# Adaptive-layer-norm transformer block with attention and expert-choice mixture of experts

A Trainium2 kernel in Tile, and a series of changes to it. Each change is traced through the code, then its result is given.

The kernel first derives modulation and gate rows from `c`, then runs attention as one software pipeline over steps `g`, four steps to a unit of one batch, one head pair and half of the queries. In these steps TensorE forms score, projection and value products in PSUM, ScalarE copies and exponentiates, VectorE tracks and subtracts the row maximum, and GpSimd adds up denominators and normalises. Tasks registered with `at` load, normalise, project and route rows of this and other batches in the same steps; `tc.manual_schedule()` keeps the written order, and Tile supplies the waits and passes slots between tiles of one tag. A tail finishes the last batch in the PSUM pools left over from attention. A threshold search then picks 512 tokens per expert, and each expert gathers its rows, runs two matmul layers and adds its result to `out` by an accumulating scatter.

## The inputs

The reference program's inputs, by name, type and shape:

~~~text
L0_attn_inputs: float32 [8, 1024, 256]
L0_attn_w_qkv: float32 [16, 3, 256, 64]
L0_attn_w_o: float32 [1024, 256]
L0_ffn_router_w: float32 [256, 8]
L0_ffn_router_b: float32 [8]
L0_ffn_w1: float32 [8, 256, 1024]
L0_ffn_b1: float32 [8, 1024]
L0_ffn_w2: float32 [8, 1024, 256]
L0_ffn_b2: float32 [8, 256]
L0_c: float32 [8, 256]
L0_wmod: float32 [256, 1536]
~~~

## The kernel

This version passes the check below.

~~~python
from contextlib import ExitStack
import concourse.bass as bass
import concourse.tile as tile
from concourse import mybir
from concourse._compat import with_exitstack
from concourse.masks import make_identity, make_upper_triangular
F32 = mybir.dt.float32
BF16 = mybir.dt.bfloat16
I32 = mybir.dt.int32
AF = mybir.ActivationFunctionType
ALU = mybir.AluOpType
AX = mybir.AxisListType
PSUM = bass.MemoryType.PSUM
DRAM = bass.MemoryType.DRAM
P = 128
EPS = 1e-5
@with_exitstack
def adaln_block(
    ctx: ExitStack,
    tc: tile.TileContext,
    x: bass.AP,
    w_qkv: bass.AP,
    w_o: bass.AP,
    router_w: bass.AP,
    router_b: bass.AP,
    w1: bass.AP,
    b1: bass.AP,
    w2: bass.AP,
    b2: bass.AP,
    c: bass.AP,
    wmod: bass.AP,
    out: bass.AP,
):
    nc = tc.nc
    B, S, D = x.shape
    H, _, _, N = w_qkv.shape
    E, _, F = w1.shape
    K = 512
    KC = D // P
    NT = S // P
    NTT = B * NT
    NP = H // 2
    QB = 512
    FC = F // P
    KT = K // P
    ROW = D + E
    WIDE = ROW + D
    scale = 1.0 / N**0.5
    const = ctx.enter_context(tc.tile_pool(name="const", bufs=1))
    dram = ctx.enter_context(tc.tile_pool(name="dram", bufs=1, space=DRAM))
    ident = const.tile([P, P], F32, name="ident")
    make_identity(nc, ident)
    ones = const.tile([P, P], F32, name="ones")
    nc.gpsimd.memset(ones, 1.0)
    mhalf = const.tile([P, 1], F32, name="mhalf")
    nc.gpsimd.memset(mhalf, -0.5)
    rw = const.tile([P, KC, E], F32, name="rw")
    nc.sync.dma_start(rw, router_w.rearrange("(k p) e -> p k e", p=P))
    rb = const.tile([P, E], F32, name="rb")
    nc.sync.dma_start(rb, router_b.rearrange("(o e) -> o e", o=1).to_broadcast([P, E]))
    ident_b = const.tile([P, P], BF16, name="ident_b")
    nc.vector.tensor_copy(ident_b, ident)
    three = const.tile([P, P], BF16, name="three")
    nc.vector.memset(three, 0.0)
    for j in range(2):
        nc.vector.memset(three[j * N : j * N + 3, :], 1.0)
    b1_sb = const.tile([P, E, FC], F32, name="b1_sb")
    nc.sync.dma_start(b1_sb, b1.rearrange("e (f p) -> p e f", p=P))
    scores = const.tile([P, KT, E, NTT // KT], F32, name="scores")
    modT = const.tile([P, 2 * KC, B], F32, name="modT")
    steps_of = const.tile([P, 16, 4], I32, name="steps_of")
    nc.gpsimd.memset(steps_of, 0)
    nc.gpsimd.iota(steps_of[:, 14, :], pattern=[[1, 4]], base=0, channel_multiplier=0)
    for s in range(14):
        nc.vector.tensor_scalar(
            steps_of[:, s, :], steps_of[:, 14, :], 28 - 2 * s, None, op0=ALU.logical_shift_left
        )
    mod_d = dram.tile([B, 3 * D], F32, name="mod_d")
    gb_d = dram.tile([B, D], F32, name="gb_d")
    rows_d = dram.tile([B * S, WIDE], F32, name="rows_d")
    with tc.tile_pool(name="setup", bufs=1) as sp, tc.tile_pool(
        name="setup_ps", bufs=2, space=PSUM
    ) as spp:
        wm = sp.tile([P, KC, 6 * D], F32, name="wm")
        nc.sync.dma_start(wm, wmod.rearrange("(k p) m -> p k m", p=P))
        c_sb = sp.tile([B, D], F32, name="c_sb")
        nc.scalar.dma_start(c_sb, c)
        sig = sp.tile([B, D], F32, name="sig")
        nc.scalar.activation(sig, c_sb, AF.Exp, scale=-1.0)
        nc.vector.tensor_scalar_add(sig, sig, 1.0)
        nc.vector.reciprocal(sig, sig)
        silu = sp.tile([B, D], F32, name="silu")
        nc.vector.tensor_mul(silu, c_sb, sig)
        sT = sp.tile([P, KC, B], F32, name="sT")
        for k in range(KC):
            pt = spp.tile([P, B], F32, tag="small", name=f"pt{k}")
            nc.tensor.transpose(pt, silu[:, k * P : (k + 1) * P], ident[:B, :B])
            nc.vector.tensor_copy(sT[:, k, :], pt)
        for m in range(2 * KC):
            pm = spp.tile([P, B], F32, tag="small", name=f"pm{m}")
            for k in range(KC):
                nc.tensor.matmul(
                    pm, wm[:, k, m * P : (m + 1) * P], sT[:, k, :],
                    start=(k == 0), stop=(k == KC - 1),
                )
            nc.vector.tensor_scalar_add(modT[:, m, :], pm, 1.0 if m >= KC else 0.0)
        mrow = sp.tile([B, 4 * D], F32, name="mrow")
        for h in range(2):
            pr = spp.tile([B, 2 * D], F32, tag="row", name=f"pr{h}")
            for k in range(KC):
                nc.tensor.matmul(
                    pr, sT[:, k, :], wm[:, k, (2 + 2 * h) * D : (4 + 2 * h) * D],
                    start=(k == 0), stop=(k == KC - 1),
                )
            nc.vector.tensor_copy(mrow[:, 2 * h * D : (2 * h + 2) * D], pr)
        nc.vector.tensor_scalar_add(mrow[:, 2 * D : 3 * D], mrow[:, 2 * D : 3 * D], 1.0)
        for i in (0, 3):
            g = mrow[:, i * D : (i + 1) * D]
            sign = sp.tile([B, D], F32, name=f"sign{i}")
            nc.vector.tensor_scalar(sign, g, 0.0, 2.0, op0=ALU.is_ge, op1=ALU.mult)
            size = sp.tile([B, D], F32, name=f"size{i}")
            nc.vector.scalar_tensor_tensor(size, g, -1.0, g, op0=ALU.mult, op1=ALU.max)
            nc.vector.tensor_scalar_max(size, size, 0.25)
            nc.vector.scalar_tensor_tensor(g, sign, -1.0, size, op0=ALU.add, op1=ALU.mult)
        nc.sync.dma_start(mod_d, mrow[:, : 3 * D])
        nc.sync.dma_start(gb_d, mrow[:, 3 * D :])
    def rstd_of(pool, mv, n, name):
        ve = pool.tile([P, n], F32, tag="ve", name=f"ve_{name}")
        nc.gpsimd.tensor_scalar(ve, mv[:, :, 1], EPS, 1.0, op0=ALU.add, op1=ALU.mult)
        rs = pool.tile([P, n], F32, tag="rs", name=f"rs_{name}")
        nc.gpsimd.tensor_tensor(rs, ve, mhalf[:, :1].to_broadcast([P, n]), ALU.pow)
        return rs
    def stats_of(pool, src, n, name):
        mv = pool.tile([P, n, nc.vector.BN_AGGR_DIM], F32, tag="mv", name=f"mv_{name}")
        for i in range(n):
            st = pool.tile([P, nc.vector.BN_STATS_DIM], F32, tag="st", name=f"st_{name}_{i}")
            nc.vector.bn_stats(st, src[:, i, :])
            nc.vector.bn_aggr(mv[:, i, :], st)
        return mv
    NSU = B * NP * 2
    PB = 16
    QH = QB // 2
    LAG = 6
    attn = ExitStack()
    wp = attn.enter_context(tc.tile_pool(name="wts", bufs=1))
    work = attn.enter_context(tc.tile_pool(name="work", bufs=2))
    small = attn.enter_context(tc.tile_pool(name="small", bufs=4))
    ps_s = attn.enter_context(tc.tile_pool(name="ps_s", bufs=2, space=PSUM))
    ps_b = attn.enter_context(tc.tile_pool(name="ps_b", bufs=1, space=PSUM))
    ps_av = attn.enter_context(tc.tile_pool(name="ps_av", bufs=1, space=PSUM))
    ps_m = attn.enter_context(tc.tile_pool(name="ps_m", bufs=1, space=PSUM))
    wq = wp.tile([P, KC, 3, H, N], F32, name="wq")
    wo = wp.tile([P, NP, D], F32, name="wo")
    parts_of = [wp.tile([P, 4, 2, N], BF16, name=f"parts{i}") for i in range(2)]
    for t in parts_of:
        nc.vector.memset(t, 0.0)
    for a in (2, 1, 0):
        for k in range(KC):
            nc.scalar.dma_start(
                wq[:, k, a],
                w_qkv[:, a, k * P : (k + 1) * P, :].rearrange("h p n -> p h n"),
            )
    nc.scalar.dma_start(wo, w_o.rearrange("(i p) d -> p i d", p=P))
    hTs, mods, qks, vs, oTs = {}, {}, {}, {}, {}
    tops, turned, rows_of, less, probs, sums, avs = {}, {}, {}, {}, {}, {}, {}
    oT_d = [dram.tile([NP, P, S], F32, name=f"oT_d{b}") for b in range(B)]
    steps = {}
    def at(g, where, f, *args):
        steps.setdefault((g, where), []).append((f, args))
    def run(g, where):
        for f, args in steps.pop((g, where), ()):
            f(*args)
    ln_x = {}
    def ln_load(b, t):
        ln_x[b, t] = small.tile([P, 2, D], F32, tag="lnx", name=f"lnx{b}_{t}", bufs=2)
        nc.sync.dma_start(
            ln_x[b, t], x[b, 2 * t * P : (2 * t + 2) * P, :].rearrange("(i p) d -> p i d", p=P)
        )
    def ln_stats(b, t):
        ln_x[b, t] = ln_x[b, t], stats_of(small, ln_x[b, t], 2, f"a{b}_{t}")
    def ln_norm(b, t):
        xt, mv = ln_x[b, t]
        rs = rstd_of(small, mv, 2, f"a{b}_{t}")
        for i in range(2):
            nc.gpsimd.tensor_scalar(
                xt[:, i, :], xt[:, i, :], mv[:, i, 0:1], rs[:, i : i + 1],
                op0=ALU.subtract, op1=ALU.mult,
            )
    def ln_out(b, t):
        if t == 0:
            hTs[b] = work.tile([P, KC, S], F32, tag="hT", name=f"hT{b}")
        xt = ln_x.pop((b, t))[0]
        pt = ps_m.tile([P, KC, 2 * P], F32, tag="mm", name=f"ptx{b}_{t}")
        for k in range(KC):
            for i in range(2):
                for m in range(2):
                    c0 = k * P + m * N
                    nc.tensor.matmul(
                        pt[m * N : (m + 1) * N, k, i * P : (i + 1) * P],
                        xt[:, i, c0 : c0 + N], ident, start=True, stop=True,
                    )
        for k in range(KC):
            nc.vector.tensor_scalar(
                hTs[b][:, k, 2 * t * P : (2 * t + 2) * P], pt[:, k, :],
                modT[:, KC + k, b : b + 1], modT[:, k, b : b + 1],
                op0=ALU.mult, op1=ALU.add,
            )
    def ln_task(b, t, g):
        at(g - 4, "load", ln_load, b, t)
        at(g - 2, "post", ln_stats, b, t)
        at(g - 1, "pool", ln_norm, b, t)
        at(g, "m2", ln_out, b, t)
    def qk_task(b, p, i):
        a, half = (1, i) if i < 2 else (0, i - 2)
        if half == 0:
            qks[b, p, a] = work.tile([P, S], F32, tag="qk"[a], name=f"qk{a}_{b}_{p}")
        pq = ps_m.tile([P, 512], F32, tag="mm", name=f"pq{b}_{p}_{i}")
        sl = slice(half * 512, half * 512 + 512)
        for k in range(KC):
            for m in range(2):
                nc.tensor.matmul(
                    pq[m * N : (m + 1) * N, :], wq[:, k, a, 2 * p + m, :], hTs[b][:, k, sl],
                    start=(k == 0), stop=(k == KC - 1),
                )
        if a == 0:
            nc.scalar.mul(qks[b, p, a][:, sl], pq, scale)
        else:
            nc.scalar.copy(qks[b, p, a][:, sl], pq)
    def v_task(b, g, t):
        if t == 0:
            vs[b, g] = work.tile([P, NT, 4 * N], F32, tag="v", name=f"v{b}_{g}")
        pv = ps_m.tile([P, 2, 4 * N], F32, tag="mm", name=f"pv{b}_{g}_{t}")
        for i in range(2):
            for k in range(KC):
                for m in range(2):
                    t0 = (2 * t + i) * P + m * N
                    nc.tensor.matmul(
                        pv[m * N : (m + 1) * N, i, :], hTs[b][:, k, t0 : t0 + N],
                        wq[:, k, 2, 4 * g : 4 * g + 4, :],
                        start=(k == 0), stop=(k == KC - 1),
                    )
        nc.scalar.copy(vs[b, g][:, 2 * t : 2 * t + 2, :], pv)
    def unit(u):
        return u // (2 * NP), u // 2 % NP, u % 2
    def scores_mm(u, c):
        b, p, h = unit(u)
        qt, kt = qks[b, p, 0], qks[b, p, 1]
        ps = ps_s.tile([P, 2, QB], F32, tag="s", name=f"s{u}_{c}")
        for j in range(2):
            r = slice(j * N, (j + 1) * N)
            nc.tensor.matmul(
                ps[:, j, :], kt[r, c * P : (c + 1) * P], qt[r, h * QB : (h + 1) * QB],
                start=True, stop=True,
            )
        return ps
    def scores_out(u, c, ps):
        probs[u, c] = work.tile([P, 2, QB], F32, tag="p", name=f"p{u}_{c}", bufs=PB)
        nc.scalar.copy(probs[u, c], ps)
        if c == 0:
            return
        if c == 1:
            tops[u] = work.tile([P, 2, QB], F32, tag="top", name=f"top{u}", bufs=1)
        nc.vector.tensor_tensor(tops[u], probs[u, 0] if c == 1 else tops[u], ps, ALU.max)
    def max_turn(u):
        top = tops.pop(u)
        turned[u] = ps_s.tile([P, 8, P], F32, tag="s", name=f"tt{u}")
        for j in range(2):
            for t in range(4):
                nc.tensor.transpose(
                    turned[u][:, 4 * j + t, :], top[:, j, t * P : (t + 1) * P], ident
                )
    def split_max(u):
        nm = ps_m.tile([P, 2, 8], F32, tag="mm", name=f"nm{u}")
        nc.vector.tensor_reduce(nm[:, 0, :], turned.pop(u), AX.X, ALU.max, negate=True)
        part = [
            parts_of[u % 2][:, :, :, i].rearrange("p t j -> p j t") for i in range(3)
        ]
        whole, rest = (nm[:, i, :].rearrange("p (j t) -> p j t", j=2) for i in range(2))
        nc.vector.tensor_copy(part[0], whole)
        nc.vector.tensor_sub(rest, whole, part[0])
        nc.vector.tensor_copy(part[1], rest)
        nc.vector.tensor_sub(part[2], rest, part[1])
    def max_rows(u):
        pn = ps_m.tile([P, QB], BF16, tag="mm", name=f"pn{u}")
        for t in range(4):
            for j in range(2):
                nc.tensor.transpose(
                    pn[j * N : (j + 1) * N, t * P : (t + 1) * P],
                    parts_of[u % 2][:, t, j, :], ident_b,
                )
        rows_of[u] = work.tile([P, QB], BF16, tag="nr", name=f"nr{u}")
        nc.scalar.copy(rows_of[u], pn)
    def max_spread(u):
        less[u] = ps_b.tile([P, 2, QB], F32, tag="less", name=f"less{u}")
        rows = rows_of.pop(u)
        for j in range(2):
            r = slice(j * N, (j + 1) * N)
            nc.tensor.matmul(less[u][:, j, :], three[r, :], rows[r, :], start=True, stop=True)
    def subtract(u, c):
        nc.vector.tensor_tensor(probs[u, c], probs[u, c], less[u], ALU.add)
    def exp_of(u, c):
        nc.scalar.activation(probs[u, c], probs[u, c], AF.Exp)
    def values_mm(u, c):
        b, p, h = unit(u)
        if c == 0:
            avs[u] = ps_av.tile([P, QB], F32, tag="av", name=f"av{u}")
        v, pT = vs[b, p // 2], probs[u, c]
        for j in range(2):
            hh = 2 * (p % 2) + j
            nc.tensor.matmul(
                avs[u][j * N : (j + 1) * N, :], v[:, c, hh * N : (hh + 1) * N], pT[:, j, :],
                start=(c == 0), stop=(c == NT - 1),
            )
    def values_out(u):
        b, p, h = unit(u)
        if h == 0:
            oTs[b, p] = work.tile([P, S], F32, tag="oT", name=f"oT{b}_{p}", bufs=2)
        nc.scalar.copy(oTs[b, p][:, h * QB : (h + 1) * QB], avs.pop(u))
    def add_up(u, i):
        pts = [probs.pop((u, 2 * i + k)) for k in range(2)]
        if i == 0:
            sums[u] = work.tile([P, 2, QB], F32, tag="acc", name=f"acc{u}")
            nc.gpsimd.tensor_tensor(sums[u], pts[0], pts[1], ALU.add)
        else:
            for pt in pts:
                nc.gpsimd.tensor_tensor(sums[u], sums[u], pt, ALU.add)
    den_d, rden_d = {}, {}
    at_hand = {(B - 1, p): None for p in (NP - 2, NP - 1)}
    def den_out(u):
        pd = ps_m.tile([P, QH], F32, tag="mm", name=f"pd{u}")
        den_mm(pd, sums.pop(u))
        den_store(u, pd)
    def den_mm(pd, src, start=True, stop=True):
        for j in range(2):
            for i in range(2):
                r = (2 * j + i) * 32
                nc.tensor.matmul(
                    pd[r : r + 32, :], ones[:, :32], src[:, j, i * QH : (i + 1) * QH],
                    start=start, stop=stop, tile_position=(0, r),
                )
    def den_store(u, pd):
        b, p, h = unit(u)
        den = small.tile([P, QH], F32, tag="den", name=f"den{u}", bufs=2)
        nc.scalar.copy(den, pd)
        if h == 0:
            den_d[b, p] = dram.tile([2, S], F32, name=f"den_d{b}_{p}")
        nc.sync.dma_start(
            den_d[b, p][:, h * QB : (h + 1) * QB].rearrange("j (i q) -> j i q", i=2),
            den[::32, :],
        )
    dens = {}
    def den_load(b, p):
        dens[b, p] = small.tile([P, 2 * S // P], F32, tag="dq", name=f"dq{b}_{p}", bufs=2)
        nc.sync.dma_start(
            dens[b, p], den_d.pop((b, p)).rearrange("j s -> (j s)").rearrange("(p c) -> p c", p=P)
        )
    def den_inv(b, p):
        nc.vector.reciprocal(dens[b, p], dens[b, p])
        rd = dram.tile([2, S], F32, name=f"rden_d{b}_{p}")
        nc.sync.dma_start(
            rd.rearrange("j s -> (j s)").rearrange("(p c) -> p c", p=P), dens.pop((b, p))
        )
        rden_d[b, p] = rd
    def den_spread(b, p):
        dens[b, p] = work.tile([P, S], F32, tag="rb", name=f"rb{b}_{p}", bufs=1)
        rd = rden_d.pop((b, p))
        for j in range(2):
            nc.sync.dma_start(
                dens[b, p][j * N : (j + 1) * N, :], rd[j : j + 1, :].to_broadcast([N, S])
            )
    def den_mul(b, p):
        oT = oTs.pop((b, p))
        if (b, p) == (B - 1, NP - 1):
            nc.vector.tensor_mul(oT, oT, dens.pop((b, p)))
        else:
            nc.gpsimd.tensor_tensor(oT, oT, dens.pop((b, p)), ALU.mult)
        if (b, p) in at_hand:
            at_hand[b, p] = oT
        else:
            nc.sync.dma_start(oT_d[b][p], oT)
    o_x, o_h, o_t = {}, {}, {}
    def out_load(b, t):
        if t == 0:
            mods[b] = work.tile([P, 3, D], F32, tag="mod", name=f"mod{b}", bufs=1)
            nc.sync.dma_start(
                mods[b].rearrange("p m d -> p (m d)"),
                mod_d[b : b + 1, :].to_broadcast([P, 3 * D]),
            )
        o_x[b, t] = small.tile([P, 1, D], F32, tag="ox", name=f"ox{b}_{t}", bufs=3)
        nc.sync.dma_start(o_x[b, t][:, 0, :], x[b, t * P : (t + 1) * P, :])
        o_t[b, t] = work.tile([P, NP, P], F32, tag="ot", name=f"ot{b}_{t}")
        nc.sync.dma_start(
            o_t[b, t], oT_d[b][:, :, t * P : (t + 1) * P].rearrange("n p s -> p n s")
        )
    def out_proj(pool, b, t):
        n = f"{b}_{t}"
        po = pool.tile([P, D], F32, tag="mm", name=f"po{n}")
        ot = o_t.pop((b, t))
        for p in range(NP):
            for m in range(2):
                nc.tensor.matmul(
                    po[m * N : (m + 1) * N, :], ot[:, p, m * N : (m + 1) * N], wo[:, p, :],
                    start=(p == 0), stop=(p == NP - 1),
                )
        out_add(b, t, po)
    def out_add(b, t, po):
        n = f"{b}_{t}"
        x1 = o_x[b, t]
        tmp = small.tile([P, D], F32, tag="at", name=f"at{n}", bufs=2)
        nc.vector.tensor_mul(tmp, po, mods[b][:, 0, :])
        nc.vector.tensor_add(x1[:, 0, :], x1[:, 0, :], tmp)
        nc.sync.dma_start(out[b, t * P : (t + 1) * P, :], x1[:, 0, :])
        o_h[b, t] = stats_of(small, x1, 1, f"b{n}")
    def out_norm(b, t):
        n = f"{b}_{t}"
        mv = o_h[b, t]
        rs = rstd_of(small, mv, 1, f"b{n}")
        x1 = o_x.pop((b, t))[:, 0, :]
        row = small.tile([P, ROW], F32, tag="row", name=f"row{n}", bufs=6)
        h2 = row[:, :D]
        eng = nc.vector if b == B - 1 else nc.gpsimd
        eng.tensor_scalar(h2, x1, mv[:, 0, 0:1], rs, op0=ALU.subtract, op1=ALU.mult)
        nc.gpsimd.tensor_mul(h2, h2, mods[b][:, 2, :])
        nc.gpsimd.tensor_add(h2, h2, mods[b][:, 1, :])
        o_h[b, t] = row
    def out_turn(pool, b, t, tag="mm"):
        n = f"{b}_{t}"
        pt = pool.tile([P, 2, KC, P], F32, tag=tag, name=f"pth{n}")
        for i in range(2):
            h2 = o_h[b, t + i]
            for k in range(KC):
                for m in range(2):
                    c0 = k * P + m * N
                    nc.tensor.matmul(
                        pt[m * N : (m + 1) * N, i, k, :], h2[:, c0 : c0 + N], ident,
                        start=True, stop=True,
                    )
        h2T = small.tile([P, 2, KC, P], F32, tag="h2T", name=f"h2T{n}", bufs=1)
        nc.scalar.copy(h2T, pt)
        o_x[b, t] = h2T
    def out_route(pool, b, t, tag="mm"):
        n = f"{b}_{t}"
        h2T = o_x.pop((b, t))
        pl = pool.tile([P, 2, E], F32, tag=tag, name=f"pl{n}")
        for i in range(2):
            for k in range(KC):
                for m in range(2):
                    nc.tensor.matmul(
                        pl[m * N : (m + 1) * N, i, :], h2T[:, i, k, m * N : (m + 1) * N],
                        rw[:, k, :], start=(k == 0), stop=(k == KC - 1),
                    )
        lg = small.tile([P, 2, E], F32, tag="lg", name=f"lg{n}")
        nc.vector.tensor_add(lg, pl, rb.unsqueeze(1).to_broadcast([P, 2, E]))
        nm = small.tile([P, 2], F32, tag="rnm", name=f"rnm{n}")
        nc.vector.tensor_reduce(nm, lg, AX.X, ALU.max, negate=True)
        o_x[b, t] = lg, nm
    def out_exp(b, t):
        n = f"{b}_{t}"
        lg, nm = o_x[b, t]
        ex = small.tile([P, 2, E], F32, tag="ex", name=f"ex{n}")
        for i in range(2):
            nc.scalar.activation(ex[:, i, :], lg[:, i, :], AF.Exp, bias=nm[:, i : i + 1])
        o_x[b, t] = ex
    def out_score(b, t):
        n = f"{b}_{t}"
        ex = o_x.pop((b, t))
        den = small.tile([P, 2], F32, tag="rden2", name=f"rd{n}")
        nc.vector.tensor_reduce(den, ex, AX.X, ALU.add)
        nc.vector.reciprocal(den, den)
        for i in range(2):
            row = o_h[b, t + i]
            nc.vector.tensor_scalar_mul(row[:, D:], ex[:, i, :], den[:, i : i + 1])
    def out_store(b, t):
        tt = b * NT + t
        for i in range(2):
            row = o_h.pop((b, t + i))
            ct, ci = divmod(tt + i, KT)
            nc.gpsimd.tensor_copy(scores[:, ci, :, ct], row[:, D:])
            nc.sync.dma_start(rows_d[(tt + i) * P : (tt + i + 1) * P, :ROW], row)
    def gates(b):
        nc.sync.dma_start(
            rows_d[b * S : (b + 1) * S, ROW:], gb_d[b : b + 1, :].to_broadcast([S, D])
        )
    def last_load(t):
        b = B - 1
        o_t[b, t] = work.tile([P, NP - 2, P], F32, tag="p", name=f"ot{b}_{t}", bufs=PB)
        nc.sync.dma_start(
            o_t[b, t], oT_d[b][: NP - 2, :, t * P : (t + 1) * P].rearrange("n p s -> p n s")
        )
    taken = set()
    def free_slot(g):
        while g in taken or g % 4 == 0:
            g += 1
        taken.add(g)
        return g
    for t in range(NT // 2):
        ln_task(0, t, -23 + 3 * t)
    for b in range(B):
        for p in range(NP):
            P0 = 8 * (b * NP + p)
            for i, g in enumerate((-7, -6, -5, -2)):
                at(P0 + g, "m1", qk_task, b, p, i)
            if p % 2 == 0:
                for t, g in enumerate((-9, -3, -1, 5)):
                    at(P0 + g, "m1", v_task, b, p // 2, t)
            if (b, p) == (B - 1, NP - 1):
                continue
            at(P0 + 17, "load", den_load, b, p)
            at(P0 + 18, "post", den_inv, b, p)
            at(P0 + 19, "load", den_spread, b, p)
            at(P0 + 20, "pool", den_mul, b, p)
        if b + 1 < B:
            for t in range(NT):
                g = free_slot(64 * (b + 1) + 18 + 2 * t)
                at(g - 2, "load", out_load, b, t)
                at(g, "m2", out_proj, ps_m, b, t)
                at(g + 1, "pool", out_norm, b, t)
                if t % 2:
                    g = free_slot(g + 2)
                    at(g, "m2", out_turn, ps_m, b, t - 1)
                    g = free_slot(g + 1)
                    at(g, "m2", out_route, ps_m, b, t - 1)
                    at(g + 1, "post", out_exp, b, t - 1)
                    at(g + 2, "post", out_score, b, t - 1)
                    at(g + 3, "pool", out_store, b, t - 1)
            for t in range(NT // 2):
                ln_task(b + 1, t, free_slot(64 * b + (20 if b == 0 else 44) + 3 * t))
    for u in range(NSU):
        at(4 * u + 4, "m1", max_rows, u)
        if u < NSU - 1:
            at(4 * u + 12, "m2", den_out, u)
    for b in range(B):
        at(64 * b + 30, "load", gates, b)
    for t in range(NT):
        at(4 * NSU + (3 if t < NT // 2 else 4), "load", last_load, t)
    with tc.manual_schedule():
        g = -28
        while g < 4 * NSU + LAG or steps:
            u, gm = divmod(g, 4)
            run(g, "load")
            if gm == 0 and 0 < u <= NSU:
                split_max(u - 1)
            if gm == 1 and 0 < u <= NSU:
                max_spread(u - 1)
            u1, gm1 = divmod(g - LAG + 1, 4)
            late = [(u1, 2 * gm1 + i) for i in range(2) if 0 <= u1 < NSU]
            for uc in late:
                subtract(*uc)
            if 0 <= u < NSU:
                for c in (2 * gm, 2 * gm + 1):
                    scores_out(u, c, scores_mm(u, c))
            run(g, "m1")
            run(g, "post")
            for uc in late:
                exp_of(*uc)
            u1, gm1 = divmod(g - LAG, 4)
            if 0 <= u1 < NSU:
                for c in (2 * gm1, 2 * gm1 + 1):
                    values_mm(u1, c)
                    if u1 == NSU - 1:
                        if c == 0:
                            pd_last = ps_s.tile([P, QH], F32, tag="s", name="pd_last")
                        den_mm(pd_last, probs.pop((u1, c)), start=(c == 0), stop=(c == NT - 1))
                if gm1 == 3:
                    values_out(u1)
                if u1 < NSU - 1:
                    add_up(u1, gm1)
            run(g, "pool")
            run(g, "m2")
            if gm == 3 and 0 <= u < NSU:
                max_turn(u)
            g += 1
        b = B - 1
        den_store(NSU - 1, pd_last)
        den_load(b, NP - 1)
        den_inv(b, NP - 1)
        den_spread(b, NP - 1)
        mods[b] = work.tile([P, 3, D], F32, tag="mod", name=f"mod{b}", bufs=1)
        nc.sync.dma_start(
            mods[b].rearrange("p m d -> p (m d)"), mod_d[b : b + 1, :].to_broadcast([P, 3 * D])
        )
        for i in range(2):
            xs = work.tile([P, 4, D], F32, tag="p", name=f"xs{i}", bufs=PB)
            nc.sync.dma_start(
                xs, x[b, i * 4 * P : (i + 1) * 4 * P, :].rearrange("(t p) d -> p t d", p=P)
            )
            for t in range(4):
                o_x[b, 4 * i + t] = xs[:, t : t + 1, :]
        pos = []
        for pool, tag, n in (
            (ps_s, "s", 2), (ps_b, "less", 2), (ps_m, "mm", 1), (ps_av, "av", 1), (ps_s, "s", 2)
        ):
            po = pool.tile([P, n, 512], F32, tag=tag, name=f"po_last{len(pos)}")
            pos += [po[:, i, :D] for i in range(n)]
        def add_pair(t, p, src):
            for m in range(2):
                nc.tensor.matmul(
                    pos[t][m * N : (m + 1) * N, :], src[:, m * N : (m + 1) * N],
                    wo[:, p, :], start=(p == 0), stop=(p == NP - 1),
                )
        for t in range(NT):
            for p in range(NP - 1):
                if p < NP - 2:
                    add_pair(t, p, o_t[b, t][:, p, :])
                else:
                    add_pair(t, p, at_hand[b, p][:, t * P : (t + 1) * P])
        den_mul(b, NP - 1)
        for t in range(NT):
            add_pair(t, NP - 1, at_hand[b, NP - 1][:, t * P : (t + 1) * P])
        for s in range(NT + 5):
            if s < NT:
                out_add(b, s, pos[s])
            if 1 <= s < NT + 1:
                out_norm(b, s - 1)
            if s % 2 == 0 and 2 <= s < NT + 2:
                out_turn(*((ps_s, b, 0, "s") if s == 2 else (ps_m, b, s - 2)))
            if s % 2 and 3 <= s < NT + 3:
                out_route(ps_b, b, s - 3, tag="less")
                out_exp(b, s - 3)
            if s % 2 == 0 and 4 <= s < NT + 4:
                out_score(b, s - 4)
                out_store(b, s - 4)
    assert not steps, sorted(steps)
    attn.close()
    wts = ctx.enter_context(tc.tile_pool(name="ewts", bufs=4))
    ex_w = {}
    def load_expert(e):
        w1_sb = wts.tile([P, KC, F], F32, tag="w1", name=f"w1_{e}")
        nc.sync.dma_start(w1_sb, w1[e].rearrange("(k p) f -> p k f", p=P))
        w2_sb = wts.tile([P, FC, D], F32, tag="w2", name=f"w2_{e}")
        nc.scalar.dma_start(w2_sb, w2[e].rearrange("(f p) d -> p f d", p=P))
        ex_w[e] = w1_sb, w2_sb
    for e in range(4):
        load_expert(e)
    rt = ctx.enter_context(tc.tile_pool(name="route", bufs=1))
    C = NTT // KT
    lo = rt.tile([P, KT, E, C], I32, name="lo")
    hi = rt.tile([P, KT, E, C], I32, name="hi")
    iota_lo = rt.tile([P, P], F32, name="iota_lo")
    iota_hi = rt.tile([P, KT], F32, name="iota_hi")
    part = rt.tile([P, 1], F32, name="part")
    first = rt.tile([P, KT, C], F32, name="first")
    b2_sb = rt.tile([P, E, D], F32, name="b2_sb")
    nc.sync.dma_start(
        b2_sb.rearrange("p e d -> p (e d)"),
        b2.rearrange("(o e) d -> o (e d)", o=1).to_broadcast([P, E * D]),
    )
    with tc.tile_pool(name="search", bufs=2) as se, tc.tile_pool(
        name="pos", bufs=1
    ) as po_, tc.tile_pool(name="se_ps", bufs=2, space=PSUM) as sps, tc.tile_pool(
        name="pos_ps", bufs=1, space=PSUM
    ) as pps:
        for dst, pattern, mult in (
            (iota_lo, [[1, P]], 0), (iota_hi, [[1, KT]], 0), (part, [[0, 1]], 1),
            (first, [[P, KT], [P * KT, C]], 0),
        ):
            i = po_.tile(list(dst.shape), I32, name=f"i_{dst.name}")
            nc.gpsimd.iota(i, pattern=pattern, base=0, channel_multiplier=mult)
            nc.gpsimd.tensor_copy(dst, i)
        whole = po_.tile([P, E, C], F32, name="whole")
        nc.gpsimd.memset(whole, 1.0)
        for base, sign in ((0, 1), (C - 1, -1)):
            nc.gpsimd.affine_select(
                out=whole, in_=whole, pattern=[[-sign * C, E], [0, C]], base=base,
                channel_multiplier=sign, compare_op=ALU.is_ge, fill=0.0,
            )
        whole = whole.rearrange("p e c -> p (e c)")
        earlier = po_.tile([P, P], F32, name="earlier")
        make_upper_triangular(nc, earlier, 1.0, diag=False)
        nc.gpsimd.tensor_mul(earlier, earlier, whole)
        zeros = po_.tile([P, K], F32, name="zeros")
        nc.gpsimd.memset(zeros, 0.0)
        p_sc = pps.tile([P, KT, P], F32, name="p_sc")
        for i in range(KT):
            nc.tensor.transpose(
                p_sc[:, i, :], scores[:, i].rearrange("p e c -> p (e c)"), ident
            )
        sc = po_.tile([P, K], F32, name="sc")
        nc.vector.tensor_copy(sc, p_sc.rearrange("p i t -> p (i t)"))
        cand = se.tile([P, 4], I32, tag="cand", name="cand")
        nc.vector.tensor_copy(cand, steps_of[:, 0, :])
        for s in range(15):
            bit = 28 - 2 * s
            cnt = se.tile([P, 3], F32, tag="cnt", name=f"cnt{s}")
            for k in range(3):
                above = se.tile([P, K], F32, tag="above", name=f"above{s}_{k}")
                nc.vector.tensor_scalar(
                    above, sc, cand.bitcast(F32)[:, k + 1 : k + 2], 0.0,
                    op0=ALU.is_ge, op1=ALU.add, accum_out=cnt[:, k : k + 1],
                )
            pc = sps.tile([P, 3], F32, tag="pc", name=f"pc{s}")
            nc.tensor.matmul(pc, whole, cnt, start=True, stop=True)
            base = se.tile([P, 4], I32, tag="base", name=f"base{s}")
            nc.vector.tensor_tensor(
                base, cand[:, :1].to_broadcast([P, 4]), steps_of[:, s + 1, :], ALU.bitwise_or
            )
            ge = se.tile([P, 3], F32, tag="ge", name=f"ge{s}")
            num = se.tile([P, 1], F32, tag="num", name=f"num{s}")
            nc.vector.tensor_scalar(
                ge, pc, float(K), 0.0, op0=ALU.is_ge, op1=ALU.add, accum_out=num
            )
            inc = se.tile([P, 1], I32, tag="inc", name=f"inc{s}")
            nc.vector.tensor_scalar(inc, num, float(1 << bit), None, op0=ALU.mult)
            cand = se.tile([P, 4], I32, tag="cand", name=f"cand{s}")
            nc.vector.tensor_tensor(
                cand, base, inc.to_broadcast([P, 4]), ALU.bitwise_or
            )
        thr = cand.bitcast(F32)[:, :1]
        gt = po_.tile([P, K], F32, name="gt")
        eq = po_.tile([P, K], F32, name="eq")
        n2 = po_.tile([P, 2], F32, name="n2")
        for m, i, op in ((eq, 1, ALU.is_equal), (gt, 0, ALU.is_gt)):
            nc.vector.tensor_scalar(
                m, sc, thr, 0.0, op0=op, op1=ALU.add, accum_out=n2[:, i : i + 1]
            )
        p_n = pps.tile([P, 2], F32, name="p_n")
        nc.tensor.matmul(p_n[:, 1:2], earlier, n2[:, 1:2], start=True, stop=True)
        nc.tensor.matmul(p_n[:, 0:1], whole, n2[:, 0:1], start=True, stop=True)
        up = po_.tile([P, K], F32, name="up")
        nc.vector.tensor_tensor_scan(up, zeros, eq, 0.0, ALU.add, ALU.add)
        rest = po_.tile([P, 1], F32, name="rest")
        nc.vector.tensor_scalar(rest, p_n[:, 0:1], -1.0, float(K), op0=ALU.mult, op1=ALU.add)
        nc.vector.tensor_sub(rest, rest, p_n[:, 1:2])
        nc.vector.scalar_tensor_tensor(eq, up, rest, eq, op0=ALU.is_le, op1=ALU.mult)
        nc.vector.tensor_add(gt, gt, eq)
        nc.vector.tensor_tensor_scan(up, zeros, gt, 0.0, ALU.add, ALU.add)
        p_up = pps.tile([P, 1], F32, name="p_up")
        nc.tensor.matmul(p_up, earlier, up[:, K - 1 :], start=True, stop=True)
        off = po_.tile([P, 1], F32, name="off")
        nc.vector.tensor_copy(off, p_up)
        nc.vector.scalar_tensor_tensor(up, up, off, gt, op0=ALU.add, op1=ALU.mult)
        p_no = pps.tile([P, KT, P], F32, name="p_no")
        for i in range(KT):
            nc.tensor.transpose(p_no[:, i, :], up[:, i * P : (i + 1) * P], ident)
        slot = po_.tile([P, KT, E, C], I32, name="slot")
        nc.vector.tensor_scalar_add(
            slot, p_no.rearrange("p i (e c) -> p i e c", e=E), -1.0
        )
        nc.vector.tensor_single_scalar(lo, slot, P - 1, op=ALU.bitwise_and)
        nc.vector.tensor_single_scalar(
            hi, slot, P.bit_length() - 1, op=ALU.arith_shift_right
        )
    ew = ctx.enter_context(tc.tile_pool(name="ework", bufs=2))
    ps_ids = ctx.enter_context(tc.tile_pool(name="ps_ids", bufs=1, space=PSUM))
    ps_x = ctx.enter_context(tc.tile_pool(name="ps_x", bufs=2, space=PSUM))
    ps_h = ctx.enter_context(tc.tile_pool(name="ps_h", bufs=3, space=PSUM))
    ps_o = ctx.enter_context(tc.tile_pool(name="ps_o", bufs=2, space=PSUM))
    out_rows = out.rearrange("b s d -> (b s) d")
    chosen = {}
    def entries(e):
        at_hi = ew.tile([P, KT, C, KT], F32, tag="at_hi", name=f"at_hi{e}")
        nc.vector.tensor_tensor(
            at_hi, hi[:, :, e, :].unsqueeze(3).to_broadcast([P, KT, C, KT]),
            iota_hi.unsqueeze(1).unsqueeze(1).to_broadcast([P, KT, C, KT]), ALU.is_equal,
        )
        ids = ew.tile([P, KT, C, 2 * KT], BF16, tag="ids", name=f"ids{e}")
        nc.vector.tensor_tensor(
            ids[:, :, :, :KT], at_hi, first.unsqueeze(3).to_broadcast([P, KT, C, KT]), ALU.mult
        )
        nc.vector.tensor_scalar(ids[:, :, :, KT:], at_hi, part, None, op0=ALU.mult)
        chosen[e] = ids, ps_ids.tile([P, 2 * KT], F32, tag="pi", name=f"pi{e}")
    def choose(e, i):
        ids, pi = chosen[e]
        hot = ew.tile([P, C, P], BF16, tag="hot", name=f"hot{e}_{i}")
        nc.vector.tensor_tensor(
            hot,
            iota_lo.unsqueeze(1).to_broadcast([P, C, P]),
            lo[:, i, e, :].unsqueeze(2).to_broadcast([P, C, P]),
            ALU.is_equal,
        )
        for c_ in range(C):
            nc.tensor.matmul(
                pi, hot[:, c_, :], ids[:, i, c_, :],
                start=(i == 0 and c_ == 0), stop=(i == KT - 1 and c_ == C - 1),
            )
    def gather(e):
        pi = chosen[e][1]
        parts = ew.tile([P, 2 * KT], F32, tag="parts", name=f"parts{e}")
        nc.vector.tensor_copy(parts, pi)
        tok = ew.tile([P, KT], I32, tag="tok", name=f"tok{e}")
        nc.vector.tensor_add(tok, parts[:, :KT], parts[:, KT:])
        rows = []
        for j in range(KT):
            row = ew.tile([P, WIDE], F32, tag=f"row{j}", name=f"erow{e}_{j}")
            nc.gpsimd.indirect_dma_start(
                out=row, out_offset=None, in_=rows_d,
                in_offset=bass.IndirectOffsetOnAxis(ap=tok[:, j : j + 1], axis=0),
            )
            rows.append(row)
        chosen[e] = tok, rows
    def turn(e):
        tok, rows = chosen[e]
        xT = ew.tile([P, KC, K], F32, tag="xT", name=f"xT{e}")
        for k in range(KC):
            px = ps_x.tile([P, K], F32, tag="px", name=f"px{e}_{k}")
            for j in range(KT):
                nc.tensor.transpose(
                    px[:, j * P : (j + 1) * P], rows[j][:, k * P : (k + 1) * P], ident
                )
            nc.vector.tensor_copy(xT[:, k, :], px)
        h1 = ew.tile([P, FC, K], F32, tag="h1", name=f"h1_{e}")
        chosen[e] = tok, rows, xT, h1
    def inner(e, f):
        tok, rows, xT, h1 = chosen[e]
        ph = ps_h.tile([P, K], F32, tag="ph", name=f"ph{e}_{f}")
        for k in range(KC):
            nc.tensor.matmul(
                ph, ex_w[e][0][:, k, f * P : (f + 1) * P], xT[:, k, :],
                start=(k == 0), stop=(k == KC - 1),
            )
        nc.scalar.activation(h1[:, f, :], ph, AF.Relu, bias=b1_sb[:, e, f : f + 1])
    def outer(e, j):
        tok, rows, xT, h1 = chosen[e]
        po = ps_o.tile([P, D], F32, tag="po", name=f"peo{e}_{j}")
        for f in range(FC):
            nc.tensor.matmul(
                po, h1[:, f, j * P : (j + 1) * P], ex_w[e][1][:, f, :],
                start=(f == 0), stop=(f == FC - 1),
            )
        eo = ew.tile([P, D], F32, tag="eo", name=f"eo{e}_{j}", bufs=4)
        nc.vector.tensor_add(eo, po, b2_sb[:, e, :])
        nc.vector.scalar_tensor_tensor(
            eo, eo, rows[j][:, D + e : D + e + 1], rows[j][:, ROW:], op0=ALU.mult, op1=ALU.mult
        )
        nc.gpsimd.indirect_dma_start(
            out=out_rows,
            out_offset=bass.IndirectOffsetOnAxis(ap=tok[:, j : j + 1], axis=0),
            in_=eo, in_offset=None, compute_op=ALU.add,
        )
    with tc.manual_schedule():
        entries(0)
        for i in range(KT):
            choose(0, i)
        gather(0)
        turn(0)
        for e in range(E):
            more = e + 1 < E
            if more:
                entries(e + 1)
            for f in range(FC):
                inner(e, f)
                if more and f in (1, 3, 4, 6):
                    choose(e + 1, (1, 3, 4, 6).index(f))
            if more:
                gather(e + 1)
            for j in range(KT):
                outer(e, j)
                if more and j == 2:
                    turn(e + 1)
            if e + 4 < E:
                load_expert(e + 4)
_INS = [
    "L0_attn_inputs", "L0_attn_w_qkv", "L0_attn_w_o", "L0_ffn_router_w", "L0_ffn_router_b",
    "L0_ffn_w1", "L0_ffn_b1", "L0_ffn_w2", "L0_ffn_b2", "L0_c", "L0_wmod",
]
_OUTS = [((8, 1024, 256), "float32")]
def kernel(**inputs):
    import numpy as _np
    import concourse.bacc as _bacc
    import concourse.tile as _tile
    from concourse import mybir as _mybir
    from concourse.bass_utils import run_bass_kernel_spmd as _run
    nc = _bacc.Bacc("TRN2", target_bir_lowering=False, num_devices=1)
    arrays, args = {}, []
    for name in _INS:
        a = _np.ascontiguousarray(inputs[name])
        arrays[f"in_{name}_dram"] = a
        args.append(nc.dram_tensor(f"in_{name}_dram", a.shape, _mybir.dt.from_np(a.dtype), kind="ExternalInput").ap())
    for i, (shape, dtype) in enumerate(_OUTS):
        dt = _mybir.dt.from_np(_np.dtype(dtype))
        args.append(nc.dram_tensor(f"out_{i}_dram", shape, dt, kind="ExternalOutput").ap())
    with _tile.TileContext(nc) as tc:
        adaln_block(tc, *args)
    r = _run(nc, [arrays], core_ids=[0])
    got = tuple(r.results[0][f"out_{i}_dram"] for i in range(len(_OUTS)))
    return got[0]
~~~

## The check

Each version is built for the chip and then run in the instruction-level simulator with its race detector on. The run must end, and the outputs must be finite and agree with the reference within bounds. A version can fail by a data race (a PSUM bank conflict among them), a semaphore race, a deadlock, NaN or inf, wrong values, a read of memory that it has not written, or a refusal by the build. The simulator fills memory that was never written with NaN and refuses most reads of bytes that still belong to an earlier tile. Tile gives a tile its slot at its first write; tiles of one tag take their slots in the order in which the code first writes them, while other ready work may be reordered; a deadlock over slots is found when the kernel is built.

## Change 1, to the kernel above

~~~diff
--- before.py
+++ after.py
@@ -605,13 +605,11 @@
                 else:
                     add_pair(t, p, at_hand[b, p][:, t * P : (t + 1) * P])
         den_mul(b, NP - 1)
-        for t in range(NT):
-            add_pair(t, NP - 1, at_hand[b, NP - 1][:, t * P : (t + 1) * P])
         for s in range(NT + 5):
             if s < NT:
+                add_pair(s, NP - 1, at_hand[b, NP - 1][:, s * P : (s + 1) * P])
                 out_add(b, s, pos[s])
-            if 1 <= s < NT + 1:
-                out_norm(b, s - 1)
+                out_norm(b, s)
             if s % 2 == 0 and 2 <= s < NT + 2:
                 out_turn(*((ps_s, b, 0, "s") if s == 2 else (ps_m, b, s - 2)))
             if s % 2 and 3 <= s < NT + 3:
~~~

The change moves the last pair's `add_pair` calls into the closing loop, directly before each `out_add`, and calls `out_norm` in the same step as `out_add`. Two things are to be checked: whether every PSUM slot that `out_turn` and `out_route` take over holds only `pos` entries already read by `out_add`, and whether the six `row` slots suffice with `out_norm` a step earlier.

`pos` draws on five tiles: entries 0 and 1 from `ps_s`, 2 and 3 from `ps_b`, 4 from `ps_m`, 5 from `ps_av`, 6 and 7 from `ps_s`. Each entry has a 2 KiB bank of its own. A group left open after pair 6 therefore keeps its written bits, since a starting matmul clears only its own bank (the Trainium skill, "PSUM — Partial Sum Buffer").

Step `s` issues `add_pair(s, ...)`, then `out_add(b, s, pos[s])`, then any taker. `out_turn` takes the first `ps_s` tile's slot at `s == 2`, after reads 0 and 1. `out_route` takes `less` at 3, after reads 2 and 3. `out_turn` takes `mm` at 4, after read 4. Nothing takes entries 5 to 7. Each takeover waits only on reads issued before it.

Row `t` is now first written in step `t`, so rows 0 to 5 fill six slots. `out_store` frees rows 0 and 1 at `s == 4`; rows 6 and 7 need slots at 6 and 7. Batch 6's rows were stored inside the main loop, which runs until `steps` is empty. Six slots suffice.

Verdict: it passes the check.

Result: the version passed the check.

## Change 2, to the kernel above

~~~diff
--- before.py
+++ after.py
@@ -270,8 +270,9 @@
                     turned[u][:, 4 * j + t, :], top[:, j, t * P : (t + 1) * P], ident
                 )
     def split_max(u):
-        nm = ps_m.tile([P, 2, 8], F32, tag="mm", name=f"nm{u}")
-        nc.vector.tensor_reduce(nm[:, 0, :], turned.pop(u), AX.X, ALU.max, negate=True)
+        tt = turned.pop(u)
+        nm = tt[:, :2, :8]
+        nc.vector.tensor_reduce(nm[:, 0, :], tt, AX.X, ALU.max, negate=True)
         part = [
             parts_of[u % 2][:, :, :, i].rearrange("p t j -> p j t") for i in range(3)
         ]
@@ -488,13 +489,14 @@
             o_t[b, t], oT_d[b][: NP - 2, :, t * P : (t + 1) * P].rearrange("n p s -> p n s")
         )
     taken = set()
-    def free_slot(g):
-        while g in taken or g % 4 == 0:
+    def free_slot(g, behind=False):
+        while g in taken or g % 4 == 0 or behind != (g % 4 == 3):
             g += 1
         taken.add(g)
         return g
     for t in range(NT // 2):
         ln_task(0, t, -23 + 3 * t)
+        ln_task(1, t, free_slot(39 + 4 * t, True))
     for b in range(B):
         for p in range(NP):
             P0 = 8 * (b * NP + p)
@@ -510,21 +512,22 @@
             at(P0 + 19, "load", den_spread, b, p)
             at(P0 + 20, "pool", den_mul, b, p)
         if b + 1 < B:
+            if b + 2 < B:
+                for t in range(NT // 2):
+                    ln_task(b + 2, t, free_slot(64 * (b + 1) + 39 + 4 * t, True))
             for t in range(NT):
-                g = free_slot(64 * (b + 1) + 18 + 2 * t)
+                g = free_slot(64 * (b + 1) + 19 + 4 * t, True)
                 at(g - 2, "load", out_load, b, t)
                 at(g, "m2", out_proj, ps_m, b, t)
                 at(g + 1, "pool", out_norm, b, t)
                 if t % 2:
-                    g = free_slot(g + 2)
+                    g = free_slot(g + 2, True)
                     at(g, "m2", out_turn, ps_m, b, t - 1)
                     g = free_slot(g + 1)
                     at(g, "m2", out_route, ps_m, b, t - 1)
                     at(g + 1, "post", out_exp, b, t - 1)
                     at(g + 2, "post", out_score, b, t - 1)
                     at(g + 3, "pool", out_store, b, t - 1)
-            for t in range(NT // 2):
-                ln_task(b + 1, t, free_slot(64 * b + (20 if b == 0 else 44) + 3 * t))
     for u in range(NSU):
         at(4 * u + 4, "m1", max_rows, u)
         if u < NSU - 1:
@@ -538,17 +541,17 @@
         while g < 4 * NSU + LAG or steps:
             u, gm = divmod(g, 4)
             run(g, "load")
-            if gm == 0 and 0 < u <= NSU:
-                split_max(u - 1)
             if gm == 1 and 0 < u <= NSU:
                 max_spread(u - 1)
             u1, gm1 = divmod(g - LAG + 1, 4)
             late = [(u1, 2 * gm1 + i) for i in range(2) if 0 <= u1 < NSU]
-            for uc in late:
+            for uc in late[: 1 if gm == 3 else 2]:
                 subtract(*uc)
             if 0 <= u < NSU:
                 for c in (2 * gm, 2 * gm + 1):
                     scores_out(u, c, scores_mm(u, c))
+            if gm == 3 and late:
+                subtract(*late[1])
             run(g, "m1")
             run(g, "post")
             for uc in late:
@@ -565,10 +568,11 @@
                     values_out(u1)
                 if u1 < NSU - 1:
                     add_up(u1, gm1)
+            if gm == 3 and 0 <= u < NSU:
+                max_turn(u)
+                split_max(u)
             run(g, "pool")
             run(g, "m2")
-            if gm == 3 and 0 <= u < NSU:
-                max_turn(u)
             g += 1
         b = B - 1
         den_store(NSU - 1, pd_last)
~~~

The change keeps `nm` inside the `turned` tile, runs `max_turn` and `split_max` together before the `pool` and `m2` tasks, and reassigns task slots through `free_slot`. Two things are to be checked: whether `tensor_reduce` reads every element of `tt` before its output overwrites it, and whether the new slots keep each `ln_task`, `out_load` and `out_store` in step with its producers, consumers and buffers.

`tt` holds eight rows of 128 elements per partition, and `nm[:, 0, :]` is columns 0 to 7 of row 0. Result r is complete only once row r has been read, so even the first result lands in a consumed row. `tensor_reduce` has only the 1× program (the Trainium skill, "VectorE: DVE Perf Modes"), so no second port is still reading elsewhere. `rest` lies in row 1 and is written by a later `tensor_sub`.

`ln_out` of batch b+1 falls at 64b+39, 43, 47 and 51, before its first `v_task` at 64b+55. Loads run four steps ahead, so two `lnx` tiles are live, matching `bufs=2`. Batch b's last `den_mul` is at 64(b+1)+12, before its first `out_load` at +17. Its last `out_norm` comes by +76, before `mod` is reloaded at +81. In the main loop at most two rows await `out_store`, against six slots.

`split_max(u)` fills `parts_of` at 4u+3, and `max_rows` reads it at 4u+4. With `gm == 3`, `late[:1]` and `late[1]` subtract each chunk once, before `exp_of`.

Verdict: it passes the check.

Result: the version passed the check.

## Change 3, on top of change 2

~~~diff
--- before.py
+++ after.py
@@ -270,9 +270,8 @@
                     turned[u][:, 4 * j + t, :], top[:, j, t * P : (t + 1) * P], ident
                 )
     def split_max(u):
-        tt = turned.pop(u)
-        nm = tt[:, :2, :8]
-        nc.vector.tensor_reduce(nm[:, 0, :], tt, AX.X, ALU.max, negate=True)
+        nm = ps_m.tile([P, 2, 8], F32, tag="mm", name=f"nm{u}")
+        nc.vector.tensor_reduce(nm[:, 0, :], turned.pop(u), AX.X, ALU.max, negate=True)
         part = [
             parts_of[u % 2][:, :, :, i].rearrange("p t j -> p j t") for i in range(3)
         ]
~~~

The change gives `nm` in `split_max` its own `ps_m` tile under tag `mm` again, instead of a slice of the `turned` tile. Two things are to be checked: whether the single `mm` slot can pass from the `m1` tasks to `nm` and on to the `m2` tasks without a circular wait, and whether `turned` is released before later `scores_mm` tiles need its `ps_s` slot.

In a step with `gm == 3` at most one `m1` task uses `mm`: `qk_task` at `P0 - 5`, or `v_task` at `P0 - 9` or `P0 - 1`. TensorE fills that tile and a ScalarE `mul` or `copy` reads it inside the task. `split_max` then writes `nm` on VectorE and reads it in its copies and subtractions, after which an `m2` task may write its own tile.

The reduction waits for that read and for the transposes of `max_turn`. The read waits for matmuls already issued. The transposes wait for the last `ALU.max` into `tops[u]`, which precedes the reduction on VectorE. They also stand ahead of the `m2` matmuls on TensorE, so the `m2` wait for `nm` cannot hold them up. Every wait points to earlier work, and no circle forms.

Tag `s` has two slots, and its order is scores 6, scores 7, `turned`, then scores 0 and 1 of the next unit. Scores 1 needs the slot of `turned`. The only reader of `turned` is the reduction at 4u+3, issued before that `scores_mm` at 4u+4, so the slot is released in time.

Verdict: it passes the check.

Result: the version passed the check.
